# A change to a kernel

A Trainium2 kernel in raw Bass. Each change is traced through the code before it is run; then its result is given, and at the end why.

## The inputs

From the reference program:

~~~python
kernel_name = 'mk_dlrm_tower_d1_rec_r8_2d8ee4'
~~~

The reference program's inputs, by name, type and shape:

~~~text
dense_ctx: float32 [2048, 16]
ids: int32 [2048, 16]
tbl_0: float32 [12500, 16]
tbl_1: float32 [1250, 16]
tbl_2: float32 [1250, 16]
tbl_3: float32 [125000, 16]
tbl_4: float32 [1000, 16]
tbl_5: float32 [1250, 16]
tbl_6: float32 [12500, 16]
tbl_7: float32 [1000, 16]
tbl_8: float32 [12500, 16]
tbl_9: float32 [125000, 16]
tbl_10: float32 [1000, 16]
tbl_11: float32 [12500, 16]
tbl_12: float32 [1250, 16]
tbl_13: float32 [1000, 16]
tbl_14: float32 [125000, 16]
tbl_15: float32 [1000, 16]
r_x0: float32 [2048, 39, 16]
W_top1: float32 [272, 512]
b_top1: float32 [512]
W_top2: float32 [512, 256]
b_top2: float32 [256]
W_top3: float32 [256, 1]
L0_rec_w: float32 [16, 16, 16]
L0_rec_alpha: float32 [624, 16]
L0_rec_hv: float32 [16, 16, 1]
~~~

## The kernel

This version passes the check below. Parts that the changes do not touch are left out, as marked.

~~~python
from contextlib import ExitStack
import concourse.bass as bass
from concourse import mybir
B, F, S, D, K = 2048, 39, 16, 16, 16
P = 128
HB = 256
NH = B // HB
CH = 2 * HB
NCH = B // CH
UNITS = 2 * ((F + 7) // 8)
BT = CH // P
NT = B // P
FT = (F + 7) // 8
HP = D // 2
QH = HP // 2
CW = 8
ZW = 2 * K
H1, H2 = 512, 256
VOCAB = [12500, 1250, 1250, 125000, 1000, 1250, 12500, 1000, 12500, 125000, 1000, 12500, 1250, 1000, 125000, 1000]
TP = 125
PACKS = [[5, 1, 2, 4], [7, 10, 13, 15]]
HOT = PACKS[0] + PACKS[1]
KT = {f: VOCAB[f] // TP for f in HOT}
KT_AT = {f: sum(KT[g] for g in HOT[:n]) for n, f in enumerate(HOT)}
KT_ALL = sum(KT.values())
PACK_K = [sum(KT[f] for f in pack) for pack in PACKS]
WIDEST = max(len(pack) for pack in PACKS)
SIZES = [(0, 3, 10), (3, 8, 8)]
assert all(KT[f] == size for lo, hi, size in SIZES for f in HOT[lo:hi])
SIZE_OF = {f: n for n, (lo, hi, _) in enumerate(SIZES) for f in HOT[lo:hi]}
UH = FT
FILL_OF = [0, 0, 1, 1, 2]
FILL_UNITS = [[0, 1], [2, 3], [4]]
X_TILES = 3
UNIT_TILE = [0, 0, 1, 1, 2]
LAST_UNIT = [1, 3, 4]
TILE_ROWS = [32, 32, 16]
X_ROWS = sum(TILE_ROWS)
# ... lines 39 to 44 stand in the diff
    found = []
    for ft in range(FT):
        fs = range(8 * ft, min(8 * ft + 8, F))
        found.append(next((base, inner) for base in range(S * D) for inner in range(4, 9)
                          if all(0 <= 256 * f // F - (base + 13 * (f % 8 // 2) + inner * (f % 2))
                                 and (256 * f + 255) // F - (base + 13 * (f % 8 // 2) + inner * (f % 2)) < CW
                                 for f in fs)))
    return found
WINDOWS = _windows()
def window_start(f):
    base, inner = WINDOWS[f // 8]
    return base + 13 * (f % 8 // 2) + inner * (f % 2)
# ... lines 57 to 87 stand in the diff
def program(nc, t):
    fp32, bf16, fp16, i32 = mybir.dt.float32, mybir.dt.bfloat16, mybir.dt.float16, mybir.dt.int32
    ALU, ACT = mybir.AluOpType, mybir.ActivationFunctionType
    AX = mybir.AxisListType
    ctx = ExitStack()
    with ctx:
        def sb(name, shape, dt):
            return ctx.enter_context(nc.sbuf_tensor(name, shape, dt))
        def sem(name):
            return ctx.enter_context(nc.semaphore(name))
        banks = [ctx.enter_context(nc.psum_tensor(f"bank{n}", [P, 512], fp32)) for n in range(8)]
        win_bank, o_bank, z_bank, t_bank = banks[0:3], banks[3:5], banks[5], banks[6:8]
        consts = sb("consts", [P, N_CONSTS], fp32)
        ident = consts[:, AT_IDENT:AT_IDENT + P]
        h8_mask = consts[:, AT_H_MASK:AT_H_MASK + 2]
# ... lines 103 to 108 stand in the diff
        v_dk = sb("v_dk", [P, 2, D], fp32)
        v_diag = sb("v_diag", [P, 2, 2 * P], fp32)
        m_w = sb("m_w", [P, UH, 2 * P], fp32)
        table = sb("table", [TP, KT_ALL, D], fp32)
# ... lines 113 to 120 stand in the diff
        x0 = sb("x0", [P, NX, HP * HB], fp32)
        warm = sb("warm", [P, 2], fp32)
        prod = sb("prod", [P, NPROD, HP * HB], fp32)
        spare = prod[:].rearrange("p a c -> p (a c)")
        n_win = FT * D // 2 * P // 2
        windows_c = spare[:, 0:n_win].bitcast(bf16).rearrange("p (g d c) -> p g d c", g=FT, d=D // 2)
        ab = spare[:, n_win:n_win + FT * P].rearrange("p (g c) -> p g c", g=FT)
        ab_t = spare[:, n_win + FT * P:n_win + 3 * FT * P].rearrange("p (s m) -> p s m", s=2)
        at_rest = n_win + 3 * FT * P
        rest = [spare[0:TP, at_rest + n * max(PACK_K) * D:at_rest + (n + 1) * max(PACK_K) * D].rearrange("p (k d) -> p k d", d=D)
                for n in range(2)]
        assert at_rest + 2 * max(PACK_K) * D <= NPROD * HP * HB
        tower = sb("tower", [P, 10 * HB], fp32)
        h1 = tower[:, 0:4 * HB].rearrange("p (a c) -> p a c", a=H1 // P)
        h2 = tower[:, 4 * HB:6 * HB].rearrange("p (a c) -> p a c", a=H2 // P)
        z_t = tower[:, 6 * HB:10 * HB].rearrange("p (n a c) -> p n a c", n=2, a=2)
        ids_hot = tower[0:len(HOT), 0:B].bitcast(i32)
        w1_ctx = sb("w1_ctx", [P, CW1 + CX], fp32)
        w1_ctx_rest = sb("w1_ctx_rest", [P, 2, CW1 + CX], fp32)
        w1_ctx_p = sb("w1_ctx_p", [P, 3, CW1 + CX], bf16)
        ctx_stack = sb("ctx_stack", [P, B], bf16)
        w1_stack = sb("w1_stack", [P, H1], bf16)
        ctx_low = sb("ctx_low", [D, B], bf16)
        w1_low = sb("w1_low", [D, H1], bf16)
        w1_z = sb("w1_z", [P, 2, H1], fp32)
# ... lines 146 to 154 stand in the diff
        in_w_hv = sem("in_w_hv")
        in_alpha = sem("in_alpha")
# ... lines 157 to 162 stand in the diff
        ctx_split = sem("ctx_split")
        ctx_rest = sem("ctx_rest")
        ctx_stored = sem("ctx_stored")
        y_stored = [sem(f"y_stored_{n}") for n in range(2)]
        warm_set = sem("warm_set")
        ids_cast = sem("ids_cast")
        padded = sem("padded")
        v_made = sem("v_made")
        v_spread = sem("v_spread")
        alpha_split = sem("alpha_split")
        alpha_rest = sem("alpha_rest")
        table_split = sem("table_split")
        table_rest = sem("table_rest")
        ab_summed = sem("ab_summed")
        ab_kept = sem("ab_kept")
        ab_turned = sem("ab_turned")
        ab_t_kept = sem("ab_t_kept")
        m_summed = sem("m_summed")
        m_kept = sem("m_kept")
        hot_made = sem("hot_made")
        hot_used = sem("hot_used")
        rows_kept = sem("rows_kept")
        e_spread = sem("e_spread")
        win_turned = sem("win_turned")
        prod_made = sem("prod_made")
        z_summed = sem("z_summed")
# ... lines 189 to 196 stand in the diff
            return 2 * c + p
        @block.sync
        def _(sp):
            def load_x0(tile):
                n, j = divmod(tile, X_TILES)
                row = n * X_ROWS + sum(TILE_ROWS[:j])
                if tile >= NX:
                    was_n, was_j = divmod(tile - NX, X_TILES)
                    sp.wait_ge(prod_made, was_n * UH + LAST_UNIT[was_j] + 1)
                sp.dma_start(x0[:, tile % NX, :], t["x0"][row:row + TILE_ROWS[j], :].unsqueeze(1).to_broadcast(
# ... lines 207 to 226 stand in the diff
                    sp.dma_start(t["w1_ctx_parts"][part].rearrange("r a c -> (r a) c"), w1_ctx_p[:, part, :]).then_inc(ctx_stored, 16)
            def load_ctx_stacks():
                sp.wait_ge(ctx_stored, 16 * 3)
                for part in range(3):
                    at = [n for n in range(8) if STACK_X[n] == part]
                    rows = t["w1_ctx_parts"][part]
                    sp.dma_start(ctx_stack[at[0] * D:(at[-1] + 1) * D, :].rearrange("p (a c) -> p a c", a=CB),
                                 rows[:, :, CW1:].unsqueeze(0).to_broadcast([len(at), D, CB, CX])).then_inc(in_tower, 16)
                rows = t["w1_ctx_parts"].rearrange("s r a c -> (s r) a c")[:, :, 0:CW1]
                sp.dma_start(w1_stack[0:6 * D, :].rearrange("p (a c) -> p a c", a=CB),
                             rows.unsqueeze(0).to_broadcast([2, 3 * D, CB, CW1])).then_inc(in_tower, 16)
                sp.dma_start(w1_stack[6 * D:, :].rearrange("p (a c) -> p a c", a=CB), rows[0:2 * D]).then_inc(in_tower, 16)
                low = t["w1_ctx_parts"][2]
                sp.dma_start(ctx_low[:].rearrange("p (a c) -> p a c", a=CB), low[:, :, CW1:]).then_inc(in_tower, 16)
# ... lines 241 to 253 stand in the diff
                store_y(n)
            for n in range(2):
# ... lines 256 to 263 stand in the diff
                            nc.gpsimd.indirect_dma_start(
                                out=e[:, tile, f * D:(f + 1) * D], out_offset=None, in_=t[f"tbl_{f}"][:, :],
                                in_offset=bass.IndirectOffsetOnAxis(ap=ids_all[:, tile, f:f + 1], axis=0)
                            ).then_inc(gathered[n][j], 16)
        @block.vector
        def _(dve):
# ... lines 270 to 281 stand in the diff
                for i, f in enumerate(PACKS[p]):
# ... lines 283 to 301 stand in the diff
            for n in range(3):
                src = alpha[:] if n == 0 else alpha_r[:, n - 1, :, :]
                if n > 0:
                    dve.wait_ge(alpha_rest, n)
                nc.vector.tensor_copy(alpha_p[:, :, n, :], src).then_inc(alpha_split, 1)
# ... lines 307 to 345 stand in the diff
                j = FILL_OF[g]
                dve.wait_ge(in_x0[tile % NX], 16 * (tile // NX + 1))
                dve.wait_ge(win_turned, fill_at(n, j) + 1)
                if s >= NPROD:
                    dve.wait_ge(z_summed, s - NPROD + 1)
                at = FILL_UNITS[j].index(g) * HB
                nc.vector.tensor_tensor(
                    prod[:, s % NPROD, :].rearrange("p (q b) -> p q b", q=HP), x0[:, tile % NX, :].rearrange("p (q b) -> p q b", q=HP),
                    win_bank[j][:, at:at + HB].unsqueeze(1).to_broadcast([P, HP, HB]), ALU.mult).then_inc(prod_made, 1)
            def split_ctx(n):
                dve.wait_ge(ctx_split, n + 1)
                if n == 1:
# ... lines 358 to 373 stand in the diff
                kind, n, m = job
# ... lines 375 to 382 stand in the diff
                    made = nc.scalar.activation(h2[:, m, :], src[:, 0:HB], ACT.Relu, bias=b2[:, m:m + 1])
# ... lines 384 to 390 stand in the diff
                for i in range(j + 1):
                    act.wait_ge(gathered[n][i], 16 * 2 * len(GATHERED[i]))
                if n >= 2:
                    act.wait_ge(win_turned, fill_at(n - 2, j) + 1)
                if n == 0 and j == 2:
                    act.wait_ge(padded, 1)
                for ft in range(2 * j, min(2 * j + 2, FT)):
                    base, inner = WINDOWS[ft]
                    for lo in range(2):
                        src = bass.AP(e, 2 * n * EC + base + inner * lo, [[NT * EC, P], [EC, 2], [13, 4], [0, 2], [1, CW]])
                        dst = bass.AP(e_cols, n % 2 * 2 * UH * P + ft * P + 2 * CW * lo,
# ... lines 402 to 447 stand in the diff
            def fill_t(job):
                kind, n, m = job
                at = JOB_AT[job]
                out = t_bank[at % 2]
# ... lines 452 to 459 stand in the diff
                    nc.tensor.matmul(out[:, 0:HB], w1_stack[:, w], ctx_stack[:, x], start=True, stop=False)
                    nc.tensor.matmul(out[:, 0:HB], w1_low[:, w], ctx_low[:, x], start=False, stop=False)
                    if m == 0:
                        pe.wait_ge(z_kept, n + 1)
                    nc.tensor.matmul(out[:, 0:HB], w1_z[:, 0, w], z_t[:, n % 2, 0, :], start=False, stop=False)
                    made = nc.tensor.matmul(out[:, 0:HB], w1_z[:, 1, w], z_t[:, n % 2, 1, :], start=False, stop=True)
                elif kind == "l2":
                    for k in range(H1 // P):
                        if m == 0:
# ... lines 469 to 477 stand in the diff
                if k == 0 and (c, p) != (0, 0):
                    pe.wait_ge(rows_kept, pack_at(c, p))
                for i, f in enumerate(PACKS[p]):
                    if k >= KT[f]:
                        continue
                    for bt in range(BT):
                        at = (i % 2 * BT + bt) * 3 * D
                        made = nc.tensor.matmul(o_bank[i // 2][:, at:at + 3 * D],
                                                onehot[:, PLANE_AT[c, p, k] % NPLANE, i, bt * P:(bt + 1) * P],
                                                parts[:, KT_AT[f] + k, :, :].rearrange("p s d -> p (s d)"),
                                                start=k == 0 and i % 2 == 0 and bt == 0, stop=k == KT[f] - 1, skip_group_check=True)
                made.then_inc(hot_used, 1)
            def turn_windows(n, j):
                pe.wait_ge(e_spread, fill_at(n, j) + 1)
                if n > 0:
                    pe.wait_ge(prod_made, UH * (n - 1) + FILL_UNITS[j][-1] + 1)
                for i, g in enumerate(FILL_UNITS[j]):
                    for bt in range(2):
                        if j < 2:
                            src = e_cols[:, n % 2, bt, 2 * j * P + i:(2 * j + 2) * P:2]
                        else:
                            src = e_cols[:, n % 2, bt, 4 * P:]
                        made = nc.tensor.transpose(win_bank[j][:, i * HB + bt * P:i * HB + (bt + 1) * P], src, ident)
                made.then_inc(win_turned, 1)
            def contract(s):
                n, g = divmod(s, UH)
                if g == 0 and n > 0:
                    pe.wait_ge(z_kept, n)
                pe.wait_ge(prod_made, s + 1)
                for hp in range(HP):
                    a, q = divmod(hp, QH)
                    made = nc.tensor.matmul(z_bank[q * ZW:(q + 1) * ZW, a * HB:(a + 1) * HB], m_w[:, g, hp * ZW:(hp + 1) * ZW],
# ... lines 510 to 523 stand in the diff
                        if g < 4:
                            w = ab_t[:, a, g // 2 * 2 * P + g % 2:(g // 2 + 1) * 2 * P:2]
                        else:
                            w = ab_t[:, a, 4 * P:]
                        made = nc.tensor.matmul(bank[:, i * 2 * P:(i + 1) * 2 * P], w, v_diag[:, a, :], start=a == 0, stop=a == 1)
                made.then_inc(m_summed, 1)
            pe.wait_ge(pick_made, 1)
            for job in JOBS[BEFORE]:
# ... lines 532 to 570 stand in the diff
    part = np.arange(P)
    windows_c = np.zeros((P, FT, D // 2, 2, 8, CW), np.uint16)
    for f in range(F):
        for g in range(256):
            j, d = divmod(g, D)
            windows_c[(f % 8) * 16 + j, f // 8, d // 2, d % 2, f % 8, (256 * f + g) // F - window_start(f)] = 0x3F80
    h_mask = ((part[:, None] // CW) % 2 == np.arange(2 * P)[None, :] % 2).astype(np.float32)
    k_mask = (part[:, None] % K == np.arange(K)[None, :]).astype(np.float32)
    first_row = -part[:, None] * np.array([size for _, _, size in SIZES], np.float32)
    return {"windows_c": windows_c.reshape(P, FT, D // 2, P),
            "consts": np.concatenate([np.eye(P, dtype=np.float32), h_mask, k_mask, first_row], axis=1, dtype=np.float32)}
def kernel(**inputs):
# ... lines 583 to 585 left out
    a = {name: np.asarray(value) for name, value in inputs.items()}
    w1 = a["W_top1"]
    x0 = np.concatenate([a["r_x0"], np.zeros((B, 8 * FT - F, D), np.float32)], axis=1)
    x0 = x0.reshape(2 * NCH, HB, FT, 8, HP, 2).transpose(0, 2, 3, 5, 4, 1)
    arrays = _constants()
    arrays.update({f"tbl_{f}": a[f"tbl_{f}"] for f in range(S)})
    arrays.update({
        "ids": a["ids"], "ids_t": a["ids"].T[HOT + [f for f in range(S) if f not in HOT]],
        "x0": x0.reshape(NCH * UNITS * 2 * CW, HP * HB),
        "alpha": np.concatenate([a["L0_rec_alpha"], np.zeros((P * FT - S * F, K), np.float32)]),
# ... lines 596 to 606 left out
    t["ids_half"] = nc.dram_tensor("ids_half_dram", (S, B), mybir.dt.float16).ap()
    t["w1_ctx_parts"] = nc.dram_tensor("w1_ctx_parts_dram", (3, D, CB, CW1 + CX), mybir.dt.bfloat16).ap()
# ... lines 609 to 612 left out
~~~

## The check

Each version is built for the chip and then run in the instruction-level simulator with its race detector on. The run must end, and the outputs must be finite and agree with the reference within bounds. A version can fail by a data race, a semaphore race, a deadlock, NaN or inf, wrong values, a read of memory that it has not written, or a refusal by the build. The simulator fills memory that was never written with NaN and refuses most reads of bytes that still belong to an earlier tile.

## Change 1, to the kernel above

~~~diff
--- before.py
+++ after.py
@@ -39,6 +39,7 @@
 NX = 5
 NPROD = 3
 NPLANE = 8
+Y_TILES, QT = 4, 32
 GATHERED = [[f for f in fs if f not in HOT] for fs in ([0, 1, 2, 3, 4, 5, 6], [7, 8, 9, 10, 11, 12, 13], [14, 15])]
 FILL_PACK = [max([p for p, pack in enumerate(PACKS) for f in pack if f < top]) for top in (7, 14, 16)]
 def _windows():
@@ -57,31 +58,36 @@
 EC = max(window_start(f) for f in range(8 * FT)) + CW
 AT_IDENT, AT_H_MASK, AT_K_MASK, AT_ROW = 0, P, 3 * P, 3 * P + K
 N_CONSTS = AT_ROW + len(SIZES)
+STEPS = UH * NH
 BEFORE = -1
 PLANES = {BEFORE: [(0, 0, k) for k in range(max(KT[f] for f in PACKS[0]))],
           0: [(0, 1, k) for k in range(max(KT[f] for f in PACKS[1]))]}
 for _c in range(1, NCH):
-    _all = [(_c, p, k) for p in range(2) for k in range(max(KT[f] for f in PACKS[p]))]
-    _at = 2 * UH * (_c - 1) + 2
-    for _n, _plane in enumerate(_all):
-        PLANES.setdefault(_at + _n // 3, []).append(_plane)
+    for _p, _steps in [(0, range(2, 6)), (1, range(5, 9))] if _c == 1 else [(0, range(-1, 4)), (1, range(4, 8))]:
+        for _k in range(max(KT[f] for f in PACKS[_p])):
+            _at = 2 * UH * (_c - 1) + _steps[_k * len(_steps) // max(KT[f] for f in PACKS[_p])]
+            PLANES.setdefault(_at, []).append((_c, _p, _k))
 ALL_PLANES = [plane for s in sorted(PLANES) for plane in PLANES[s]]
 PLANE_AT = {plane: n for n, plane in enumerate(ALL_PLANES)}
 LAST_PLANE = {(c, p): max(k for (d, q, k) in ALL_PLANES if (d, q) == (c, p)) for c in range(NCH) for p in range(2)}
+KEEPS = {}
+for _s, _planes in sorted(PLANES.items()):
+    for _c, _p, _k in _planes:
+        if _k == LAST_PLANE[_c, _p] and _s != BEFORE:
+            KEEPS.setdefault(_s + 2, []).append((_c, _p))
 JOBS = {BEFORE: [("ids", 0, j) for j in range(len(HOT))]}
+for _n in range(NH):
+    for _t, _job in [(0, ("l1", _n, 0)), (1, ("l1", _n, 1)), (1, ("l1", _n, 2)), (2, ("l1", _n, 3)), (3, ("l2", _n, 0)),
+                     (4, ("l2", _n, 1)), (5, ("l3", _n, 0))]:
+        JOBS.setdefault(min(UH * (_n + 1) + _t, STEPS), []).append(_job)
+for _s in range(STEPS):
+    JOBS.get(_s, []).sort(key=lambda job: job[0] != "l3")
+ALL_JOBS = [job for s in sorted(JOBS) for job in JOBS[s]]
+JOB_AT = {job: n for n, job in enumerate(ALL_JOBS)}
+IDS_REL = {}
 for _c in range(1, NCH):
     for _j in range(len(HOT)):
-        JOBS.setdefault(2 * UH * (_c - 1) + _j // 2, []).append(("ids", _c, _j))
-for _n in range(NH):
-    _s = UH * (_n + 1)
-    for _t, _job in [(0, ("l1", _n, 0)), (1, ("l1", _n, 1)), (1, ("l1", _n, 2)), (2, ("l1", _n, 3)), (3, ("l2", _n, 0)),
-                     (4, ("l2", _n, 1)), (5, ("l3", _n, 0))]:
-        _at = min(_s + _t, UH * NH)
-        JOBS.setdefault(_at, []).append(_job)
-for _at in JOBS:
-    JOBS[_at].sort(key=lambda job: job[0] != "l3") if _at < UH * NH else None
-ALL_JOBS = [job for s in sorted(JOBS) for job in JOBS[s]]
-JOB_AT = {job: n for n, job in enumerate(ALL_JOBS)}
+        IDS_REL.setdefault(max(2 * UH * (_c - 1) - 6 + _j, 0) if _c > 1 else _j // 4, []).append((_c, _j))
 CB = 8
 CW1, CX = H1 // CB, B // CB
 STACK_X = [0, 0, 0, 1, 1, 1, 2, 2]
@@ -103,6 +109,8 @@
         h4_mask = sb("h4_mask", [P, 2], fp32)
         k_mask = consts[:, AT_K_MASK:AT_K_MASK + K]
         alpha = sb("alpha", [P, FT, K], fp32)
+        row_of = sb("row_of", [P, len(SIZES)], fp32)
+        id8 = sb("id8", [len(HOT), len(HOT)], fp32)
         alpha_r = sb("alpha_r", [P, 2, FT, K], fp32)
         alpha_p = sb("alpha_p", [P, FT, 3, K], bf16)
         w_hv = sb("w_hv", [P, 2, D + 1], fp32)
@@ -113,8 +121,8 @@
         parts = sb("parts", [TP, KT_ALL, 3, D], bf16)
         ids_all = sb("ids_all", [P, NT, S], i32)
         ids_half = sb("ids_half", [len(HOT), B], fp16)
-        pick = sb("pick", [len(HOT), len(HOT), TP], fp16)
-        ids_b = sb("ids_b", [TP, 2, len(HOT), CH], fp16)
+        pick = sb("pick", [len(HOT), len(HOT)], fp16)
+        ids_b = sb("ids_b", [P, 2, len(HOT), CH], fp16)
         onehot = sb("onehot", [TP, NPLANE, WIDEST, CH], bf16)
         e = sb("e", [P, NT, EC], fp32)
         e_cols = sb("e_cols", [P, 2, 2, UH * P], fp32)
@@ -146,9 +154,18 @@
         w2 = sb("w2", [P, H1 // P, H2], fp32)
         b_w3 = sb("b_w3", [P, (H1 + 2 * H2) // P], fp32)
         b1, b2, w3 = b_w3[:, 0:H1 // P], b_w3[:, H1 // P:(H1 + H2) // P], b_w3[:, (H1 + H2) // P:]
-        y_row = sb("y_row", [1, 2, HB], fp32)
+        w3_col = sb("w3_col", [P, H2 // P, QT], fp32)
+        y_rows = sb("y_rows", [P, 2, HB // Y_TILES], fp32)
         in_ids = sem("in_ids")
+        in_ids_0 = sem("in_ids_0")
         in_ids_hot = sem("in_ids_hot")
+        in_row = sem("in_row")
+        in_id8 = sem("in_id8")
+        ids_stored = sem("ids_stored")
+        in_ids_b = [sem(f"in_ids_b_{n}") for n in range(1, NCH)]
+        ids_rel = sem("ids_rel")
+        w3_cleared = sem("w3_cleared")
+        w3_set = sem("w3_set")
         pick_made = sem("pick_made")
         in_h4 = sem("in_h4")
         in_consts = sem("in_consts")
@@ -157,6 +174,7 @@
         in_win = sem("in_win")
         in_table = [sem(f"in_table_{p}") for p in range(2)]
         in_tower = sem("in_tower")
+        in_b_w3 = sem("in_b_w3")
         in_ctx = sem("in_ctx")
         in_x0 = [sem(f"in_x0_{slot}") for slot in range(NX)]
         gathered = [[sem(f"gathered_{n}_{j}") for j in range(3)] for n in range(NH)]
@@ -189,8 +207,10 @@
         z_kept = sem("z_kept")
         t_filled = sem("t_filled")
         t_emptied = sem("t_emptied")
-        N_TOWER_LOADS = 3 + 3 + 2 + 2
+        N_TOWER_LOADS = 2 + 3 + 2 + 2
         block = ctx.enter_context(nc.Block())
+        ab_bank, m_bank = [*win_bank, z_bank, z_bank], [win_bank[2], z_bank, win_bank[1]]
+        ab_at, ab_t_at, in_bank = [0, 0, 0, 0, P], [P, P, P, 2 * P, 3 * P], [1, 2, 3, 5, 5]
         def fill_at(n, j):
             return 3 * n + j
         def pack_at(c, p):
@@ -207,20 +227,30 @@
                     [TILE_ROWS[j], P // TILE_ROWS[j], HP * HB])).then_inc(in_x0[tile % NX], 16)
             def load_table(p):
                 for f in PACKS[p]:
-                    rows = t[f"tbl_{f}"].rearrange("(r k) d -> r (k d)", r=TP)
-                    for lo, hi in [(0, TP // 15 * 15), (TP // 15 * 15, TP)]:
-                        sp.dma_start(table[lo:hi, KT_AT[f]:KT_AT[f] + KT[f], :].rearrange("r k d -> r (k d)"), rows[lo:hi]).then_inc(in_table[p], 16)
-            sp.dma_start(ids_all[:], t["ids"].rearrange("(t p) f -> p t f", p=P)).then_inc(in_ids, 16)
+                    sp.dma_start(table[:, KT_AT[f]:KT_AT[f] + KT[f], :].rearrange("r k d -> r (k d)"),
+                                 t[f"tbl_{f}"].rearrange("(r k) d -> r (k d)", r=TP)).then_inc(in_table[p], 16)
+            ids = t["ids"].rearrange("(t p) f -> p t f", p=P)
+            sp.dma_start(ids_all[:, 0:2, :], ids[:, 0:2, :]).then_inc(in_ids_0, 16)
             sp.dma_start(alpha[:], t["alpha"].rearrange("(g p) k -> p g k", p=P)).then_inc(in_alpha, 16)
+            sp.dma_start(windows_c, t["windows_c"].bitcast(bf16)).then_inc(in_win, 16)
             load_table(0)
-            sp.dma_start(windows_c, t["windows_c"].bitcast(bf16)).then_inc(in_win, 16)
+            sp.dma_start(ids_all[:, 2:, :], ids[:, 2:, :]).then_inc(in_ids, 16)
+            for tile in range(2):
+                load_x0(tile)
             load_table(1)
-            for tile in range(NX):
+            for tile in range(2, NX):
                 load_x0(tile)
+            sp.wait_ge(ids_cast, 2)
+            sp.dma_start(t["ids_half"][0:len(HOT), :], ids_half[:]).then_inc(ids_stored, 16)
             sp.dma_start(w1_ctx[:], t["w1_ctx"]).then_inc(in_ctx, 16)
             sp.dma_start(w1_z[:], t["w1_z"].rearrange("(a p) n -> p a n", p=P)).then_inc(in_tower, 16)
-            sp.dma_start(b_w3[:], t["b_w3"]).then_inc(in_tower, 16)
+            sp.dma_start(b_w3[:], t["b_w3"]).then_inc(in_b_w3, 16)
             sp.dma_start(w2[:], t["w2"].rearrange("(a p) n -> p a n", p=P)).then_inc(in_tower, 16)
+            def load_ids(c):
+                if c > 1:
+                    sp.wait_ge(hot_made, PLANE_AT[c - 2, 1, LAST_PLANE[c - 2, 1]] + 1)
+                sp.dma_start(ids_b[:, c % 2, :, :], t["ids_half"][0:len(HOT), c * CH:(c + 1) * CH].unsqueeze(0).to_broadcast(
+                    [P, len(HOT), CH])).then_inc(in_ids_b[c - 1], 16)
             def store_ctx_parts():
                 sp.wait_ge(ctx_split, 3)
                 for part in range(3):
@@ -241,13 +271,19 @@
                 sp.dma_start(w1_low[:].rearrange("p (a c) -> p a c", a=CB), low[:, :, 0:CW1]).then_inc(in_tower, 16)
             def store_y(n):
                 sp.wait_ge(t_emptied, JOB_AT["l3", n, 0] + 1)
-                sp.dma_start(t["out"][n:n + 1, :], y_row[:, n % 2, :]).then_inc(y_stored[n % 2], 16)
+                sp.dma_start(t["out"][n].rearrange("(q b) -> q b", q=Y_TILES), y_rows[0:P:QT, n % 2, :]).then_inc(y_stored[n % 2], 16)
+            sp.wait_ge(ids_stored, 16)
+            load_ids(1)
             for tile in range(NX, X_TILES * NH):
                 load_x0(tile)
                 if tile == NX:
                     store_ctx_parts()
                 elif tile == NX + 1:
                     load_ctx_stacks()
+                elif tile == 2 * X_TILES + 2:
+                    load_ids(2)
+                elif tile == 4 * X_TILES + 2:
+                    load_ids(3)
                 if tile >= 4 * X_TILES and tile % X_TILES == 0:
                     store_y(tile // X_TILES - 4)
             for n in range(NH - 4, NH):
@@ -256,8 +292,10 @@
                 sp.wait_ge(y_stored[n], 16 * NH // 2)
         @block.gpsimd
         def _(pool):
-            pool.wait_ge(in_ids, 16)
+            pool.wait_ge(in_ids_0, 16)
             for n in range(NH):
+                if n == 1:
+                    pool.wait_ge(in_ids, 16)
                 for j in range(3):
                     for f in GATHERED[j]:
                         for tile in range(2 * n, 2 * n + 2):
@@ -270,12 +308,14 @@
             def make_plane(c, p, k):
                 pack, at = PACKS[p], len(PACKS[0]) * p
                 hi = sum(KT[f] > k for f in pack)
-                if k == 0:
+                if k == 0 and c == 0:
                     dve.wait_ge(t_emptied, JOB_AT["ids", c, at + len(pack) - 1] + 1)
+                elif k == 0:
+                    dve.wait_ge(ids_rel, (c - 1) * len(HOT) + at + len(pack))
                 n = PLANE_AT[c, p, k]
                 if n >= NPLANE:
                     dve.wait_ge(hot_used, n - NPLANE + 1)
-                nc.vector.tensor_scalar(onehot[:, n % NPLANE, 0:hi, :], ids_b[:, c % 2, at:at + hi, :],
+                nc.vector.tensor_scalar(onehot[:, n % NPLANE, 0:hi, :], ids_b[0:TP, c % 2, at:at + hi, :],
                                         float(k), None, ALU.is_equal).then_inc(hot_made, 1)
             def keep_rows(c, p):
                 dve.wait_ge(hot_used, PLANE_AT[c, p, LAST_PLANE[c, p]] + 1)
@@ -283,19 +323,16 @@
                     src = o_bank[i // 2][:, i % 2 * BT * 3 * D:(i % 2 + 1) * BT * 3 * D].rearrange("p (b s d) -> p b d s", b=BT, s=3)
                     made = nc.vector.tensor_reduce(e[:, c * BT:(c + 1) * BT, f * D:(f + 1) * D], src, AX.X, ALU.add)
                 made.then_inc(rows_kept, 1)
-            def split_table(p):
-                dve.wait_ge(in_table[p], 2 * 16 * len(PACKS[p]))
+            def split_off(p, n):
                 ks = slice(0, PACK_K[0]) if p == 0 else slice(PACK_K[0], KT_ALL)
-                for n in range(3):
-                    src = table[:, ks, :] if n == 0 else rest[n - 1][:, 0:PACK_K[p], :]
-                    if n > 0:
-                        dve.wait_ge(table_rest, 2 * p + n)
-                    nc.vector.tensor_copy(parts[:, ks, n, :], src).then_inc(table_split, 1)
-                    if n < 2:
-                        dve.wait_ge(table_split, 3 * p + n + 1)
-                        nc.vector.tensor_tensor(rest[n][:, 0:PACK_K[p], :], src, parts[:, ks, n, :], ALU.subtract).then_inc(table_rest, 1)
+                src = table[:, ks, :] if n == 0 else rest[0][:, 0:PACK_K[p], :]
+                dve.wait_ge(table_split, 3 * p + n + 1)
+                nc.vector.tensor_tensor(rest[n][:, 0:PACK_K[p], :], src, parts[:, ks, n, :], ALU.subtract).then_inc(table_rest, 1)
             nc.vector.memset(warm[:], 0.0).then_inc(warm_set, 1)
             nc.vector.memset(e[:, :, S * D:], 0.0).then_inc(padded, 1)
+            nc.vector.memset(w3_col[:], 0.0).then_inc(w3_cleared, 1)
+            dve.wait_ge(in_id8, 16)
+            nc.vector.tensor_copy(pick[:], id8[:]).then_inc(pick_made, 1)
             dve.wait_ge(in_ids_hot, 16)
             nc.vector.tensor_scalar(ids_half[:, 0:CH], ids_hot[:, 0:CH], 2048.0, None, ALU.min).then_inc(ids_cast, 1)
             dve.wait_ge(in_alpha, 16)
@@ -307,39 +344,25 @@
                 if n < 2:
                     dve.wait_ge(alpha_split, n + 1)
                     nc.vector.tensor_tensor(alpha_r[:, n, :, :], src, alpha_p[:, :, n, :], ALU.subtract).then_inc(alpha_rest, 1)
-            split_table(0)
-            dve.wait_ge(in_w_hv, 16)
-            for a in range(2):
-                made = nc.vector.tensor_scalar(v_dk[:, a, :], w_hv[:, a, 0:D], w_hv[:, a, D:D + 1], None, ALU.mult)
-            made.then_inc(v_made, 1)
-            dve.wait_ge(in_consts, 16)
-            dve.wait_ge(v_made, 1)
-            for a in range(2):
-                made = nc.vector.tensor_tensor(
-                    v_diag[:, a, :].rearrange("p (g k h) -> p g k h", g=HP, k=K),
-                    v_dk[:, a, :].rearrange("p (g h) -> p g h", g=HP).unsqueeze(2).to_broadcast([P, HP, K, 2]),
-                    k_mask.unsqueeze(1).unsqueeze(3).to_broadcast([P, HP, K, 2]), ALU.mult)
-            made.then_inc(v_spread, 1)
-            for plane in PLANES[BEFORE]:
+            nc.vector.tensor_scalar(ids_half[:, CH:], ids_hot[:, CH:], 2048.0, None, ALU.min).then_inc(ids_cast, 1)
+            for n, plane in enumerate(PLANES[BEFORE]):
                 make_plane(*plane)
-            nc.vector.tensor_scalar(ids_half[:, CH:], ids_hot[:, CH:], 2048.0, None, ALU.min).then_inc(ids_cast, 1)
-            ab_bank = [z_bank, win_bank[0], win_bank[1], win_bank[2], z_bank]
-            for ft in range(FT):
-                dve.wait_ge(ab_summed, ft + 1)
-                nc.vector.tensor_reduce(ab[:, ft, :].rearrange("p (d k) -> p d k", k=K),
-                                        ab_bank[ft][:, 0:D // 2 * 3 * K].rearrange("p (d s k) -> p d k s", s=3, k=K),
-                                        AX.X, ALU.add).then_inc(ab_kept, 1)
+                if n == 0:
+                    split_off(0, 0)
+                elif n == 2:
+                    split_off(0, 1)
+                elif n == 3:
+                    dve.wait_ge(in_consts, 16)
+                    dve.wait_ge(v_made, 1)
+                    for a in range(2):
+                        made = nc.vector.tensor_tensor(
+                            v_diag[:, a, :].rearrange("p (g k h) -> p g k h", g=HP, k=K),
+                            v_dk[:, a, :].rearrange("p (g h) -> p g h", g=HP).unsqueeze(2).to_broadcast([P, HP, K, 2]),
+                            k_mask.unsqueeze(1).unsqueeze(3).to_broadcast([P, HP, K, 2]), ALU.mult)
+                    made.then_inc(v_spread, 1)
+            split_off(1, 0)
             keep_rows(0, 0)
-            split_table(1)
-            def cut_m(n, units, bank, pair):
-                dve.wait_ge(m_summed, n + 1)
-                mask = pair.unsqueeze(1).to_broadcast([P, len(units) * P, 2])
-                nc.vector.tensor_tensor(m_w[:, units[0]:units[-1] + 1, :].rearrange("p u (a h) -> p (u a) h", h=2),
-                                        bank[:, 0:len(units) * 2 * P].rearrange("p (a h) -> p a h", h=2), mask, ALU.mult).then_inc(m_kept, 1)
-            dve.wait_ge(in_h4, 16)
-            cut_m(0, [0, 1], win_bank[2], h4_mask[:])
-            cut_m(1, [2, 3], z_bank, h4_mask[:])
-            cut_m(2, [4], win_bank[1], h8_mask)
+            split_off(1, 1)
             def multiply(s):
                 n, g = divmod(s, UH)
                 tile = n * X_TILES + UNIT_TILE[g]
@@ -358,16 +381,18 @@
                     dve.wait_ge(ctx_rest, 1)
                 nc.vector.tensor_tensor(w1_ctx_rest[:, n, :], w1_ctx[:] if n == 0 else w1_ctx_rest[:, 0, :],
                                         w1_ctx_p[:, n, :], ALU.subtract).then_inc(ctx_rest, 1)
-            ended = []
-            for s in range(UH * NH):
+            for s in range(STEPS):
+                for pack in KEEPS.get(s, []):
+                    keep_rows(*pack)
                 multiply(s)
-                for pack in ended:
-                    keep_rows(*pack)
                 for plane in PLANES.get(s, []):
                     make_plane(*plane)
-                ended = [(c, p) for c, p, k in PLANES.get(s, []) if k == LAST_PLANE[c, p]]
-                if s in (1, 2):
-                    split_ctx(s - 1)
+                if s in (2, 3):
+                    split_ctx(s - 2)
+                elif s == 4:
+                    dve.wait_ge(in_b_w3, 16)
+                    dve.wait_ge(w3_cleared, 1)
+                    nc.vector.tensor_copy(w3_col[:, :, 0:1], w3.unsqueeze(2)).then_inc(w3_set, 1)
         @block.scalar
         def _(act):
             def empty(job):
@@ -375,8 +400,8 @@
                 src = t_bank[JOB_AT[job] % 2]
                 act.wait_ge(t_filled, JOB_AT[job] + 1)
                 if kind == "ids":
-                    row = AT_ROW + SIZE_OF[HOT[m]]
-                    made = nc.scalar.activation(ids_b[:, n % 2, m, :], src[0:TP, :], ACT.Identity, bias=consts[0:TP, row:row + 1])
+                    row = SIZE_OF[HOT[m]]
+                    made = nc.scalar.activation(ids_b[0:TP, n % 2, m, :], src[0:TP, :], ACT.Identity, bias=row_of[0:TP, row:row + 1])
                 elif kind == "l1":
                     made = nc.scalar.activation(h1[:, m, :], src[:, 0:HB], ACT.Relu, bias=b1[:, m:m + 1])
                 elif kind == "l2":
@@ -384,7 +409,7 @@
                 else:
                     if n >= 2:
                         act.wait_ge(y_stored[n % 2], 16 * (n // 2))
-                    made = nc.scalar.copy(y_row[:, n % 2, :], src[0:1, 0:HB])
+                    made = nc.scalar.copy(y_rows[:, n % 2, :], src[:, 0:HB // Y_TILES])
                 made.then_inc(t_emptied, 1)
             def spread_e(n, j):
                 act.wait_ge(rows_kept, pack_at(n // 2, FILL_PACK[j]) + 1)
@@ -402,46 +427,95 @@
                                       [[4 * UH * P, P], [UH * P, 2], [4 * CW, 4], [CW, 2], [1, CW]])
                         made = nc.scalar.copy(dst, src)
                 made.then_inc(e_spread, 1)
+            def take_row_off(c, j):
+                if j == 0:
+                    act.wait_ge(in_ids_b[c - 1], 16)
+                ids = ids_b[0:TP, c % 2, j, :]
+                row = SIZE_OF[HOT[j]]
+                nc.scalar.activation(ids, ids, ACT.Identity, bias=row_of[0:TP, row:row + 1]).then_inc(ids_rel, 1)
+            def keep_part(p, n):
+                if n == 0:
+                    act.wait_ge(in_table[p], 16 * len(PACKS[p]))
+                else:
+                    act.wait_ge(table_rest, 2 * p + n)
+                ks = slice(0, PACK_K[0]) if p == 0 else slice(PACK_K[0], KT_ALL)
+                nc.scalar.copy(parts[:, ks, n, :], table[:, ks, :] if n == 0 else rest[n - 1][:, 0:PACK_K[p], :]).then_inc(table_split, 1)
+            def split_ctx(n):
+                if n == 0:
+                    act.wait_ge(in_ctx, 16)
+                else:
+                    act.wait_ge(ctx_rest, n)
+                nc.scalar.copy(w1_ctx_p[:, n, :], w1_ctx[:] if n == 0 else w1_ctx_rest[:, n - 1, :]).then_inc(ctx_split, 1)
+            def keep_z(n):
+                act.wait_ge(z_summed, UH * (n + 1))
+                nc.scalar.copy(z_t[:, n % 2, :, :].rearrange("p a c -> p (a c)"), z_bank[:]).then_inc(z_kept, 1)
+            def cut_m(units, bank, mask):
+                act.wait_ge(m_summed, units[-1] // 2 + 1)
+                for h in range(2):
+                    made = nc.scalar.activation(
+                        m_w[:, units[0]:units[-1] + 1, :].rearrange("p u (a h) -> p (u a) h", h=2)[:, :, h],
+                        bank[:, 0:len(units) * 2 * P].rearrange("p (a h) -> p a h", h=2)[:, :, h], ACT.Copy, scale=mask[:, h:h + 1])
+                made.then_inc(m_kept, 1)
             act.dma_start(ids_hot, t["ids_t"][0:len(HOT), :]).then_inc(in_ids_hot, 16)
-            act.dma_start(consts[:], t["consts"]).then_inc(in_consts, 16)
-            act.dma_start(h4_mask[:], t["consts"][0:P:2, AT_H_MASK:AT_H_MASK + 2].unsqueeze(0).to_broadcast([2, P // 2, 2])).then_inc(in_h4, 16)
+            act.dma_start(id8[:], t["consts"][0:len(HOT), 0:len(HOT)]).then_inc(in_id8, 16)
+            act.dma_start(row_of[:], t["consts"][:, AT_ROW:AT_ROW + len(SIZES)]).then_inc(in_row, 16)
             act.dma_start(w_hv[:], t["w_hv"].rearrange("(a p) h -> p a h", p=P)).then_inc(in_w_hv, 16)
             act.wait_ge(warm_set, 1)
             nc.scalar.activation(warm[:, 1:2], warm[:, 0:1], ACT.Identity)
+            act.dma_start(consts[:], t["consts"]).then_inc(in_consts, 16)
+            act.dma_start(h4_mask[:], t["consts"][0:P:2, AT_H_MASK:AT_H_MASK + 2].unsqueeze(0).to_broadcast([2, P // 2, 2])).then_inc(in_h4, 16)
+            act.wait_ge(in_row, 16)
+            for job in JOBS[BEFORE][:len(PACKS[0])]:
+                empty(job)
+            keep_part(0, 0)
+            act.wait_ge(in_w_hv, 16)
+            for a in range(2):
+                made = nc.scalar.activation(v_dk[:, a, :], w_hv[:, a, 0:D], ACT.Copy, scale=w_hv[:, a, D:D + 1])
+            made.then_inc(v_made, 1)
+            for job in JOBS[BEFORE][len(PACKS[0]):]:
+                empty(job)
+            keep_part(0, 1)
+            for ft in range(FT):
+                act.wait_ge(ab_summed, in_bank[ft])
+                nc.scalar.copy(ab[:, ft, :], ab_bank[ft][:, ab_at[ft]:ab_at[ft] + P]).then_inc(ab_kept, 1)
+                if ft == 1:
+                    keep_part(0, 2)
+            for ft in range(FT):
+                act.wait_ge(ab_turned, in_bank[ft])
+                src = ab_bank[ft][:, ab_t_at[ft]:ab_t_at[ft] + P].rearrange("p (s m c) -> p s m c", s=2, c=CW)
+                for a in range(2):
+                    made = nc.scalar.copy(ab_t[:, :, ft * P:(ft + 1) * P].rearrange("p s (m h c) -> p s m h c", h=2, c=CW)[:, a],
+                                          src[:, a].unsqueeze(2).to_broadcast([P, 8, 2, CW]))
+                made.then_inc(ab_t_kept, 1)
+            keep_part(1, 0)
             act.wait_ge(in_consts, 16)
-            nc.scalar.copy(pick[:], ident[0:len(HOT), 0:len(HOT)].unsqueeze(2).to_broadcast([len(HOT), len(HOT), TP])).then_inc(pick_made, 1)
-            for job in JOBS[BEFORE]:
-                empty(job)
-            for ft in range(FT):
-                act.wait_ge(ab_turned, 4 if ft < 4 else 5)
-                src = win_bank[ft // 4][:, ft % 4 * P:(ft % 4 + 1) * P].rearrange("p (s m c) -> p s m c", s=2, c=CW)
-                nc.scalar.copy(ab_t[:, :, ft * P:(ft + 1) * P].rearrange("p s (m h c) -> p s m h c", h=2, c=CW)[:, 0],
-                               src[:, 0].unsqueeze(2).to_broadcast([P, 8, 2, CW]))
-                nc.scalar.copy(ab_t[:, :, ft * P:(ft + 1) * P].rearrange("p s (m h c) -> p s m h c", h=2, c=CW)[:, 1],
-                               src[:, 1].unsqueeze(2).to_broadcast([P, 8, 2, CW])).then_inc(ab_t_kept, 1)
+            act.wait_ge(in_h4, 16)
+            cut_m([0, 1], m_bank[0], h4_mask[:])
+            cut_m([2, 3], m_bank[1], h4_mask[:])
+            keep_part(1, 1)
+            cut_m([4], m_bank[2], h8_mask)
             spread_e(0, 0)
-            for s in range(UH * NH):
+            keep_part(1, 2)
+            for s in range(STEPS):
                 n, g = divmod(s, UH)
+                if s == 0:
+                    split_ctx(0)
                 if g == 0 and n > 0:
-                    act.wait_ge(z_summed, s)
-                    nc.scalar.copy(z_t[:, (n - 1) % 2, :, :].rearrange("p a c -> p (a c)"), z_bank[:]).then_inc(z_kept, 1)
-                if g in (1, 3):
-                    spread_e(n, FILL_OF[g + 1])
-                elif g == 4 and n + 1 < NH:
+                    keep_z(n - 1)
+                if g in (0, 2):
+                    spread_e(n, FILL_OF[g + 2])
+                elif g == 3 and n + 1 < NH:
                     spread_e(n + 1, 0)
+                if s in (1, 2):
+                    split_ctx(s)
                 if s == UH:
-                    act.wait_ge(in_tower, 16 * N_TOWER_LOADS)
+                    act.wait_ge(in_b_w3, 16)
                 for job in JOBS.get(s, []):
                     empty(job)
-                if s in (1, 2, 3):
-                    if s == 1:
-                        act.wait_ge(in_ctx, 16)
-                    else:
-                        act.wait_ge(ctx_rest, s - 1)
-                    nc.scalar.copy(w1_ctx_p[:, s - 1, :], w1_ctx[:] if s == 1 else w1_ctx_rest[:, s - 2, :]).then_inc(ctx_split, 1)
-            act.wait_ge(z_summed, UH * NH)
-            nc.scalar.copy(z_t[:, (NH - 1) % 2, :, :].rearrange("p a c -> p (a c)"), z_bank[:]).then_inc(z_kept, 1)
-            for job in JOBS[UH * NH]:
+                for field in IDS_REL.get(s, []):
+                    take_row_off(*field)
+            keep_z(NH - 1)
+            for job in JOBS[STEPS]:
                 empty(job)
         @block.tensor
         def _(pe):
@@ -452,8 +526,8 @@
                 if at >= 2:
                     pe.wait_ge(t_emptied, at - 1)
                 if kind == "ids":
-                    pe.wait_ge(ids_cast, 1 if n == 0 else 2)
-                    made = nc.tensor.matmul(out[0:TP, :], pick[:, m, :], ids_half[:, n * CH:(n + 1) * CH], start=True, stop=True)
+                    pe.wait_ge(ids_cast, 1)
+                    made = nc.tensor.matmul(out[0:TP, :], pick[:, m:m + 1].to_broadcast([len(HOT), TP]), ids_half[:, 0:CH], start=True, stop=True)
                 elif kind == "l1":
                     x = slice(n * HB, (n + 1) * HB)
                     w = slice(m * P, (m + 1) * P)
@@ -469,9 +543,14 @@
                             pe.wait_ge(t_emptied, JOB_AT["l1", n, k] + 1)
                         made = nc.tensor.matmul(out[:, 0:HB], w2[:, k, m * P:(m + 1) * P], h1[:, k, :], start=k == 0, stop=k == H1 // P - 1)
                 else:
+                    yw = HB // Y_TILES
+                    if n == 0:
+                        pe.wait_ge(w3_set, 1)
                     for k in range(H2 // P):
                         pe.wait_ge(t_emptied, JOB_AT["l2", n, k] + 1)
-                        made = nc.tensor.matmul(out[0:1, 0:HB], w3[:, k:k + 1], h2[:, k, :], start=k == 0, stop=k == H2 // P - 1)
+                        for q in range(Y_TILES):
+                            made = nc.tensor.matmul(out[q * QT:(q + 1) * QT, 0:yw], w3_col[:, k, :], h2[:, k, q * yw:(q + 1) * yw],
+                                                    start=k == 0, stop=k == H2 // P - 1)
                 made.then_inc(t_filled, 1)
             def pick_rows(c, p, k):
                 pe.wait_ge(hot_made, PLANE_AT[c, p, k] + 1)
@@ -510,14 +589,16 @@
                                             prod[:, s % NPROD, hp * HB:(hp + 1) * HB], start=g == 0 and a == 0, stop=g == UH - 1,
                                             skip_group_check=True)
                 made.then_inc(z_summed, 1)
-            ab_bank = [z_bank, win_bank[0], win_bank[1], win_bank[2], z_bank]
             def sum_ab(ft):
-                if ft == 4:
-                    pe.wait_ge(ab_kept, 1)
                 for d in range(D // 2):
-                    made = nc.tensor.matmul(ab_bank[ft][:, d * 3 * K:(d + 1) * 3 * K], windows_c[:, ft, d, :],
-                                            alpha_p[:, ft, :, :].rearrange("p s k -> p (s k)"), start=True, stop=True)
+                    at = ab_at[ft] + d * K
+                    for n in range(3):
+                        made = nc.tensor.matmul(ab_bank[ft][:, at:at + K], windows_c[:, ft, d, :], alpha_p[:, ft, n, :],
+                                                start=n == 0, stop=n == 2)
                 made.then_inc(ab_summed, 1)
+            def turn_ab(ft):
+                pe.wait_ge(ab_kept, in_bank[ft])
+                nc.tensor.transpose(ab_bank[ft][:, ab_t_at[ft]:ab_t_at[ft] + P], ab[:, ft, :], ident).then_inc(ab_turned, 1)
             def sum_m(units, bank):
                 for i, g in enumerate(units):
                     for a in range(2):
@@ -532,39 +613,43 @@
                 fill_t(job)
             pe.wait_ge(in_win, 16)
             pe.wait_ge(alpha_split, 3)
-            for ft in range(4):
+            for ft in range(FT):
                 sum_ab(ft)
+            pe.wait_ge(in_consts, 16)
+            turn_ab(0)
+            turn_ab(1)
             pe.wait_ge(table_split, 3)
-            for plane in PLANES[BEFORE]:
+            for n, plane in enumerate(PLANES[BEFORE]):
                 pick_rows(*plane)
-            sum_ab(4)
-            pe.wait_ge(in_consts, 16)
-            for ft in range(FT):
-                pe.wait_ge(ab_kept, max(ft + 1, 2 if ft < 4 else 3))
-                nc.tensor.transpose(win_bank[ft // 4][:, ft % 4 * P:(ft % 4 + 1) * P], ab[:, ft, :], ident).then_inc(ab_turned, 1)
-            pe.wait_ge(v_spread, 1)
-            pe.wait_ge(ab_t_kept, 4)
-            sum_m([0, 1], win_bank[2])
-            sum_m([2, 3], z_bank)
-            pe.wait_ge(ab_t_kept, 5)
-            sum_m([4], win_bank[1])
+                if n in (1, 2, 3):
+                    turn_ab(n + 1)
+                elif n == 5:
+                    pe.wait_ge(v_spread, 1)
+                    pe.wait_ge(ab_t_kept, 5)
+                    sum_m([0, 1], m_bank[0])
+                elif n == 6:
+                    sum_m([2, 3], m_bank[1])
+                elif n == 7:
+                    sum_m([4], m_bank[2])
             turn_windows(0, 0)
             pe.wait_ge(table_split, 6)
             pe.wait_ge(m_kept, 3)
-            for s in range(UH * NH):
+            for s in range(STEPS):
                 n, g = divmod(s, UH)
                 if g in (1, 3):
                     turn_windows(n, FILL_OF[g + 1])
                 elif g == 4 and n + 1 < NH:
                     turn_windows(n + 1, 0)
-                contract(s)
-                for plane in PLANES.get(s, []):
+                if s > 0:
+                    contract(s - 1)
+                for plane in PLANES[0] if s == 0 else PLANES.get(s - 1, []) if s > 1 else []:
                     pick_rows(*plane)
                 if s == UH:
                     pe.wait_ge(in_tower, 16 * N_TOWER_LOADS)
                 for job in JOBS.get(s, []):
                     fill_t(job)
-            for job in JOBS[UH * NH]:
+            contract(STEPS - 1)
+            for job in JOBS[STEPS]:
                 fill_t(job)
 def _constants():
     import numpy as np
~~~

### Trace

1. Hunks in diff order.
- Constants: `Y_TILES, QT`; `PLANES` rescheduled; `KEEPS`, `IDS_REL`, `STEPS`; "ids" jobs kept only for c=0.
- Buffers: `row_of`, `id8`, `w3_col`, `y_rows` added; `pick` shrinks to [8,8]; `ids_b` grows to P partitions.
- Semaphores: ids, row, w3 and `in_b_w3` added; `N_TOWER_LOADS` loses one load.
- Banks: `ab_bank`, `m_bank`, `ab_at`, `ab_t_at`, `in_bank`.
- SP: table loads merged, ids split, `ids_half` stored and reloaded by `load_ids`, y stored from four partitions.
- DVE: table and ctx copies leave; `split_off`, `KEEPS`, w3 copy.
- ACT: `keep_part`, `cut_m`, `keep_z`, `take_row_off`, the ab copies.
- PE: `sum_ab` accumulates in three matmuls, `turn_ab`, `contract` one step late, l3 in four column tiles.

2. Aliases in `prod`. A slot has 2048 words. `windows_c` is 0..2559, `ab` 2560..3199, `ab_t` 3200..4479, `rest` 4480..5695 (PACK_K is 38 and 32). Can `multiply(0)` or `(1)` overwrite live data now that `cut_m` has left DVE? Both wait for `win_turned` 1. PE issues that transpose after all `sum_ab`, `turn_ab` and `sum_m`, and the Trainium skill's TensorE page says matmuls complete in program order. Slots 0 and 1 are therefore dead. Slot 2 holds `rest`, which `keep_part(1, 2)` reads after `spread_e(0, 0)`. `multiply(2)` needs `win_turned` 2, hence `e_spread` 2, which ACT issues after `keep_part(1, 2)`. Ordered.

3. Table split chain. `split_off(0,0)` waits `table_split` 1, `split_off(0,1)` waits 2, and `keep_part(0,1)` has waited `table_rest` 1, so DVE's own write of `rest[0]` is ordered too. `split_off(1,0)` waits 4, past the reads of `keep_part(0,1)` and `(0,2)`; `split_off(1,1)` waits 5 before it rewrites `rest[1]`. ACT waits `16 * len(PACKS[p])` = 64 for four loads.

4. Prologue cycles. PE fills all eight ids jobs, does `sum_ab`, `turn_ab(0)`, `turn_ab(1)`, then waits `table_split` 3. That needs `split_off(0,1)` after plane 2; planes 0 to 2 need `t_emptied` 4, and `split_off(0,1)` waits `table_split` 2, which ACT gives after emptying the eight ids jobs. DVE plane 8 needs `hot_used` 1, given after `table_split` 3. PE's `sum_m` at n=5 needs `ab_t_kept` 5, all five transposes being issued by n=3. `split_off(1,0)` needs `keep_part(1,0)`, which ACT reaches after those copies. `keep_part(1,1)` follows two cuts, fed by n=5 and n=6. No cycle.

5. PSUM in the prologue. z_bank carries ft 3 at 0 and ft 4 at 128, with transposes at 256 and 384. Does ACT read it while PE writes? ACT waits `ab_summed` 5 for both (`in_bank` 5), `turn_ab(3)` waits `ab_kept` 5, and ACT then waits `ab_turned` 5. Banks 0 to 2 use 1, 2, 3 the same way. Each accumulation group of three closes before the next `start` clears the bank's bits. `sum_m` reuses win 2, z and win 1 after `ab_t_kept` 5; `turn_windows(0, 1)` and `contract(0)` come after `m_kept` 3. Every bank has one user at a time.

6. `PLANES`: indexes 0–9 BEFORE, 10–17 at s=0, c=1 pack 0 18–27 at s=2..5, pack 1 28–35 at s=5..8; c=2 runs 9..13 and 14..17; c=3 19..23 and 24..27. PE picks `PLANES[0]` at s=0 and `PLANES[s-1]` for every s above 1, so none is dropped. Can PE block? At step 6 plane 28 waits `rows_kept` 3, from `KEEPS[7]`. DVE reaches 7 needing `z_summed` 4 for `multiply(6)`, already given at PE step 4, `hot_used` 24 for planes 30 and 31, then 28 for the keep; plane 27 is picked just before. At PE step 10 plane 36 waits 4, from `KEEPS[10]`, done before `multiply(10)`. PE step 15 waits 5, from `KEEPS[15]`, likewise.

7. ACT against SP. `take_row_off(2, 0)` at ACT s=4 waits `in_ids_b[1]`; SP issues that after tile 8, which needs `prod_made` 7, so `multiply(6)`. Does that need ACT past s=4? It needs `win_turned` 4, from `spread_e(1, 0)` at ACT s=3, and planes up to s=5 need `ids_rel` 8, given at ACT s=1. No cycle. For c=3, ACT s=14 needs `prod_made` 17; `multiply(16)` needs `spread_e(3, 0)` at ACT s=13, and planes at s=14 need `ids_rel` 16 from ACT s=11. `store_y(0)` before it needs ACT s=10. It clears as well.

8. Ctx chain: ACT `split_ctx(1)` at s=1 waits DVE s=2, whose keep and `multiply(2)` need only ACT s=0 (`spread_e(0, 1)`). That spread waits `rows_kept` 2, from `KEEPS[2]`, placed before `multiply(2)`; PE picks `PLANES[0]` at s=0. ACT s=2 waits DVE s=3 after giving `spread_e(0, 2)`. Tower loads: w1_z, w2, three ctx, two w1, two low = 9, matching the constant.

9. Reuse of `ids_b`. `load_ids(2)` waits `hot_made` 18, all c=0 planes; `load_ids(3)` waits 36. ACT's in-place subtraction precedes the planes through `ids_rel` (c-1)*8+4 or +8. `ids_half` in DRAM is read after `ids_stored` 16, and both casts precede the store. Values below 1250 are exact in fp16.

10. l3. `out[q*32:(q+1)*32, 0:64]` takes a [128,32] stationary and 64 columns; each quadrant has its own start at k=0, and the Trainium skill's PSUM page makes zero regions per quadrant, so k=1 accumulates properly. All 128 rows are written before the ACT copy. `w3_col` is cleared and filled under `w3_cleared`, and PE waits `w3_set`. Rows 0, 32, 64, 96 are stored as 4×64. Partition 96 outputs also occur in `contract`.

11. Operands. `pick` broadcast as stationary is [8,125] step 0; `id8` and `row_of` have their waits. Copies with a per-partition scale are within the ScalarE page's affine. `b_w3` is waited on by ACT at s=5 and DVE at s=4. `ids_all` parts: `in_ids_0` for n=0, `in_ids` from n=1. `contract(STEPS - 1)` is issued after the loop before the last jobs; `keep_z(NH - 1)` waits 40. The l3-first sort holds below STEPS, and at 40 the n=6 l3 was inserted first.

12. No fault was found. The riskiest new access is the DVE write of `prod` slot 2 over `rest`, closed by `act` running `keep_part(1, 2)` before the `spread_e` that feeds `win_turned` 2. The remaining doubt is a builder rule on the new operands. The forecast is a pass.

Verdict before the run: it passes the check (chance of passing: 80 in 100).

### Result

The version passed the check.

## Why change 1 passed

A near version failed with a data race:

~~~text
PsumBankConflict: PSUM bank conflict (core 0): Activation READ(bank0) and the earlier PE WRITE(bank0) both use PSUM bank 0, partitions 0-31, and nothing orders them: the earlier instruction is PE instruction #57 and engine Activation is only synchronized with PE instructions through #32.
Prior Instruction I-1410 :  PE Matmult out=[dt.float32@bank0_set+256:[[512, 128], [1, 16]]] in=[dt.bfloat16@alpha_p_set+96:[[240, 128], [1, 16]], dt.bfloat16@prod_set+2048:[[12288, 128], [1, 128]]] start_tensor_calc=True stop_tensor_calc=False tile_size=(128, 128) tile_position=(0, 0) 
[cut]
~~~

From that version to this one (the hunks that bear on the fault; 7 others are left out):

~~~diff
--- before.py
+++ after.py
@@ -210,7 +210,6 @@
         N_TOWER_LOADS = 2 + 3 + 2 + 2
         block = ctx.enter_context(nc.Block())
-        ab_bank, ab_t_bank, m_bank = [win_bank[0], z_bank], [win_bank[1], z_bank], [win_bank[2], z_bank, win_bank[1]]
-        def ab_t_at(ft):
-            return ft * P if ft < 4 else P
+        ab_bank, m_bank = [*win_bank, z_bank, z_bank], [win_bank[2], z_bank, win_bank[1]]
+        ab_at, ab_t_at, in_bank = [0, 0, 0, 0, P], [P, P, P, 2 * P, 3 * P], [1, 2, 3, 5, 5]
         def fill_at(n, j):
             return 3 * n + j
@@ -472,12 +477,11 @@
             keep_part(0, 1)
             for ft in range(FT):
-                act.wait_ge(ab_summed, ft + 1)
-                nc.scalar.copy(ab[:, ft, :], ab_bank[ft // 4][:, ft % 4 * P:(ft % 4 + 1) * P]).then_inc(ab_kept, 1)
+                act.wait_ge(ab_summed, in_bank[ft])
+                nc.scalar.copy(ab[:, ft, :], ab_bank[ft][:, ab_at[ft]:ab_at[ft] + P]).then_inc(ab_kept, 1)
                 if ft == 1:
                     keep_part(0, 2)
             for ft in range(FT):
-                act.wait_ge(ab_turned, ft + 1)
-                at = ab_t_at(ft)
-                src = ab_t_bank[ft // 4][:, at:at + P].rearrange("p (s m c) -> p s m c", s=2, c=CW)
+                act.wait_ge(ab_turned, in_bank[ft])
+                src = ab_bank[ft][:, ab_t_at[ft]:ab_t_at[ft] + P].rearrange("p (s m c) -> p s m c", s=2, c=CW)
                 for a in range(2):
                     made = nc.scalar.copy(ab_t[:, :, ft * P:(ft + 1) * P].rearrange("p s (m h c) -> p s m h c", h=2, c=CW)[:, a],
@@ -590,13 +592,12 @@
             def sum_ab(ft):
                 for d in range(D // 2):
-                    at = ft % 4 * P + d * K
+                    at = ab_at[ft] + d * K
                     for n in range(3):
-                        made = nc.tensor.matmul(ab_bank[ft // 4][:, at:at + K], windows_c[:, ft, d, :], alpha_p[:, ft, n, :],
+                        made = nc.tensor.matmul(ab_bank[ft][:, at:at + K], windows_c[:, ft, d, :], alpha_p[:, ft, n, :],
                                                 start=n == 0, stop=n == 2)
                 made.then_inc(ab_summed, 1)
             def turn_ab(ft):
-                pe.wait_ge(ab_kept, ft + 1)
-                at = ab_t_at(ft)
-                nc.tensor.transpose(ab_t_bank[ft // 4][:, at:at + P], ab[:, ft, :], ident).then_inc(ab_turned, 1)
+                pe.wait_ge(ab_kept, in_bank[ft])
+                nc.tensor.transpose(ab_bank[ft][:, ab_t_at[ft]:ab_t_at[ft] + P], ab[:, ft, :], ident).then_inc(ab_turned, 1)
             def sum_m(units, bank):
                 for i, g in enumerate(units):
~~~

The weakest place was the prologue's PSUM traffic: PE runs `sum_ab` for every `ft` without waiting for the copies in between, while ACT reads the sums.

In the near version `ab_bank[ft // 4]` put `ft` 0 to 3 all in `win_bank[0]`, at `ft % 4 * P`, and ACT waited only `ab_summed` at `ft + 1`. Its message shows a PE write to bank 0 at offset 256, with `alpha_p` at 96 and `windows_c` data at 2048: `ft` 2, `d` 0, first of three. It is PE #57, and Activation was synchronized only through #32. One `sum_ab` is 24 matmuls, so the reader is likely the copy of `ft` 0. Disjoint columns do not help: the message decides by bank and partitions, and the Trainium skill's PSUM page says to guard by bank × quadrant.

The passing version gives `ft` 0, 1 and 2 a bank each and puts 3 and 4 in `z_bank`, with `in_bank` of `[1, 2, 3, 5, 5]`. Both `z_bank` copies wait `ab_summed` 5. PE's next write to each bank is held by `pe.wait_ge(ab_kept, in_bank[ft])`, ACT's next read by `act.wait_ge(ab_turned, in_bank[ft])`, and PE reuses the banks only after `ab_t_kept` 5.

On a chip. No chip run of this version is shown, and a pass in the simulator leaves that open.

The trace in hindsight. The forecast was right. Step 5 decided it: both `z_bank` readers wait 5, `turn_ab(3)` waits `ab_kept` 5, and banks 0 to 2 use 1, 2 and 3. That is the place where the near version broke, although step 12 named the `rest` alias in `prod` as the riskiest access.

Step 1 is false in "table and ctx copies leave" for DVE: only the table copies leave it. The `w1_ctx_p` copies were already `nc.scalar.copy` on ACT, and DVE keeps the ctx subtraction.

The result settles step 12's doubt about a builder rule on the new operands: the build accepted them.

To carry over. When PE fills several results ahead of the ACT copies that read them, list each PSUM bank's writers and check that every read waits for the last write placed in that bank, and that the next write waits for the last read; separate columns of one bank are not enough.
